# A change to a kernel

A Trainium2 kernel in raw Bass. Each change is traced through the code before it is run; then its result is given, and at the end why.

## The inputs

From the reference program:

~~~python
kernel_name = 'mk_recurrent_d1_jaxref_r8_2f67fb'
~~~

The reference program's inputs, by name, type and shape:

~~~text
L0_attn_x: float32 [4, 512, 128]
L0_attn_W_dkv: float32 [128, 32]
L0_attn_W_uk: float32 [32, 512]
L0_attn_W_uv: float32 [32, 512]
L0_attn_W_dq: float32 [128, 64]
L0_attn_W_uq: float32 [64, 512]
L0_attn_W_qr: float32 [64, 256]
L0_attn_W_kr: float32 [128, 32]
L0_attn_W_out: float32 [512, 128]
L0_attn_idx_wq: float32 [128, 256]
L0_attn_idx_wk: float32 [128, 64]
L0_attn_idx_w: float32 [4]
L0_attn_raw_delta: float32 [16]
L0_ffn_wqkv: float32 [2, 128, 1536]
L0_ffn_q_scale: float32 [2, 64]
L0_ffn_k_scale: float32 [2, 64]
L0_ffn_wo: float32 [2, 512, 128]
L0_ffn_ln_g: float32 [2, 128]
L0_ffn_ln_b: float32 [2, 128]
L0_ffn_w1: float32 [2, 128, 682]
L0_ffn_b1: float32 [2, 682]
L0_ffn_w2: float32 [2, 341, 128]
L0_ffn_b2: float32 [2, 128]
~~~

## The kernel

This version passes the check below. Parts that the changes do not touch are left out, as marked.

~~~python
from contextlib import ExitStack
import numpy as np
import concourse.bass as bass
from concourse import mybir
B, L, D = 4, 512, 128
P = 128
TILES = L // P
WIN = 64
NW_T = P // WIN
CKV, CQ, ROPE, HALF = 32, 64, 32, 16
HEADS, DH = 8, 64
IDX_HEADS = 4
TOPK = 96
FAR = TOPK - WIN
LAYERS = 2
INNER = HEADS * DH
HID = 341
HCH = [(0, 128), (128, 128), (256, HID - 256)]
PAIRS = HEADS // 2
SLOTS = 2 * WIN
SCALE = float((DH + ROPE) ** -0.5)
NEG = -1.0e30
RB = 8
GR = P // 32
class Columns:
    def __init__(self):
        self.at, self.n = {}, 0
    def add(self, name, width):
        self.at[name] = (self.n, self.n + width)
        self.n += width
def layout():
# ... lines 32 to 42 left out
    w = Columns()
    for name, width in (("dkv4", 128), ("dq", CQ), ("kr4", 128), ("kr4p", 128), ("idxq", IDX_HEADS * DH),
                        ("idxk2", 128), ("qr", 256), ("qrp", 256), ("qkv", LAYERS * 3 * INNER),
                        ("rot", LAYERS * 2 * INNER), ("wo", LAYERS * 4 * D), ("w1", LAYERS * 2 * HID),
# ... lines 47 to 54 left out
def constants():
    c, r, _, _ = layout()
    a = np.zeros((P, c.n), np.float32)
    def put(name, v):
        a[:, c.at[name][0]:c.at[name][1]] = v
    p = np.arange(P)
    put("ident", np.eye(P))
    put("pair_ones", (p[:, None] // DH == np.arange(2)[None, :]))
    put("mean_ones", 1.0 / D)
    put("centre", np.eye(P) - 1.0 / D)
    put("istack", (p[:, None] % 32 == np.arange(32)[None, :]) & (p[:, None] < 96))
    t = np.arange(L, dtype=np.float32)
    half = np.arange(0, DH, 2, dtype=np.float32)
    inv = (1.0 / np.float32(10000.0) ** (half / np.float32(DH))).astype(np.float32)
    fr = (t[:, None] * inv[None, :]).astype(np.float32).astype(np.float64)
    fr = np.concatenate([fr, fr], 1)
    base = (half.astype(np.float64) + 0.4 * DH) / (1.4 * DH)
    power = (t.astype(np.float64) - L // 2) / float(WIN // 2)
    sc = base[None, :] ** power[:, None]
    sc = np.concatenate([sc, sc], 1)
    sg = np.where(np.arange(DH) < DH // 2, -1.0, 1.0)
    for name, f in (("cos_q", np.cos(fr) * sc * 8.0), ("sin_q", np.sin(fr) * sc * 8.0 * sg),
                    ("cos_k", np.cos(fr) / sc), ("sin_k", np.sin(fr) / sc * sg)):
        put(name, np.tile(f.T, (2, 1)))
# ... lines 79 to 83 left out
    for name, q in (("tab_a", pos), ("tab_b", np.where(pos < WIN, pos, 2 * pos - (WIN - 1)))):
        put(name + "_c", np.cos(th[:, None] * q[None, :]))
        put(name + "_s", np.sin(th[:, None] * q[None, :]) * sgn[:, None])
    m, s = (p % WIN)[:, None], np.arange(SLOTS)[None, :]
    first = (p < WIN)[:, None]
    f = (s >= m) & (s <= m + WIN)
# ... lines 90 to 117 left out
    def __init__(self, full):
        self.full, self.jobs, self.read = full, {}, None
    def start(self, pe, job, read, count):
        assert job not in self.jobs, job
        self.jobs[job] = len(self.jobs) + 1
        if self.read:
            pe.wait_ge(*self.read)
        self.read = (read, count)
    def more(self, job):
        self.jobs[job] = len(self.jobs) + 1
    def nth(self, job):
        return self.jobs[job]
class Signals:
    def __init__(self, make):
        self.of_project, self.of_latents, self.of_attend = [], [], []
        group = self.of_project
        def sem(name):
            group.append(make(name))
            return group[-1]
        def full(program):
            return [sem(f"{program}_{r}_full") for r in "xyzwu"]
# ... lines 139 to 153 left out
        self.rn_ready = sem("rn_ready")
        self.zeroed = sem("zeroed")
        self.parts_ready = sem("parts_ready")
        self.ab_ready = sem("ab_ready")
        self.k_ready = sem("k_ready")
        self.v_ready = sem("v_ready")
        self.masked_ready = sem("masked_ready")
# ... lines 161 to 229 left out
def project(nc, b, k, scope):
    F, U32 = mybir.dt.float32, mybir.dt.uint32
    ALU, ACT, AX = mybir.AluOpType, mybir.ActivationFunctionType, mybir.AxisListType
    a, C, W = k.sems, k.C, k.W
    def sb(name, shape, dt=F):
        return k.sb(name, shape, dt, scope)
    def far_width(i):
        return WIN + P * i
    far_at = [sum(far_width(j) for j in range(i)) for i in range(TILES + 1)]
    stats, mv, std, rstd = sb("stats", [P, TILES, 6]), sb("mv", [P, TILES, 2]), sb("std", [P, TILES]), sb("rstd", [P, TILES])
    qiT, kiZ = sb("qiT", [P, 2, L]), sb("kiZ", [P, 2, L])
    relu = sb("relu", [P, 2, 2, far_at[TILES]])
    score, best = sb("score", [P, 2, L]), sb("best", [P, FAR])
    idx_u, idx_f, idx_t = sb("idx_u", [P, FAR], U32), sb("idx_f", [P, FAR]), sb("idx_t", [P, FAR])
    hT = sb("hT", [P, WIN + L])
    sq, rn = sb("sq", [P, 2, L]), sb("rn", [P, L])
    root, rnorm = sb("root", [P, 2, PAIRS, TILES, 2]), sb("rnorm", [P, 2, PAIRS, TILES, 2])
    pa, pb = sb("pa", [P, 2, L]), sb("pb", [P, 2, L])
    ab, qT, kZ = sb("ab", [P, PAIRS, L]), sb("qT", [P, PAIRS, L]), sb("kZ", [P, PAIRS, 2, WIN + L])
    v = sb("v", [P, NW_T, TILES, INNER])
    S = sb("S", [P, TILES, HEADS, SLOTS])
    nmax, nbias = sb("nmax", [P, TILES, HEADS]), sb("nbias", [P, TILES, HEADS])
    rsum, rrec = sb("rsum", [P, TILES, HEADS]), sb("rrec", [P, TILES, HEADS])
    pT, oT = sb("pT", [P, 2, HEADS, P]), sb("oT", [P, PAIRS, L])
    x1, x2 = sb("x1", [P, 1 + L]), sb("x2", [P, 1 + L])
    xn = pT[:, 0, 0:TILES, :]
    spare = S[:, :, :, :].rearrange("p i h s -> p (i h s)").rearrange("p (n t) -> p n t", t=L)
    lnr, hn, gl, hid = spare[:, 0, :], spare[:, 1, :], spare[:, 3:5, :], spare[:, 5:8, :]
    rX, rY, rZ, rW, rU = (Region(full) for full in a.project_full)
    rk_wide = S[:, 0:2, :, :].rearrange("p a h s -> p (a h s)").rearrange("p (c i f) -> p c i f", c=PAIRS, i=TILES)
    def pair(n):
        return (k.X, rX) if n % 2 == 0 else (k.Y, rY)
    def sums(n):
        return (k.Ub, rU) if n < PAIRS else (k.Z[:, 0, :], rZ)
    def spread(c):
        return (k.Wb, rW) if c % 2 == 0 else (k.Ub, rU)
    def half(par):
        return slice(DH * par, DH * par + DH)
    def tile(i):
        return slice(i * P, (i + 1) * P)
    K, Q = 0, 1
    with nc.Block() as block:
        @block.tensor
        def _(pe):
            mm = nc.tensor.matmul
            rZ.start(pe, "xnT", a.xnT_ready, 1)
            pe.wait_ge(a.xn_ready, TILES)
            for i in range(TILES):
                last = nc.tensor.transpose(k.Z[:, 0, tile(i)], xn[:, i, :], C("ident"))
            last.then_inc(rZ.full, 1)
            pe.wait_ge(a.xnT_ready, 1)
            rY.start(pe, "ki", a.ki_ready, 1)
            mm(k.Y[:, 0, :], W("idxk2"), k.xnT[:, WIN:], start=True, stop=True).then_inc(rY.full, 1)
            rX.start(pe, "qi", a.qi_ready, 1)
            for c in range(2):
                last = mm(k.X[:, c, :], W("idxq", c * P, P), k.xnT[:, WIN:], start=True, stop=True)
            last.then_inc(rX.full, 1)
            pe.wait_ge(a.zeroed, 1)
            pe.wait_ge(a.ki_ready, 1)
            pe.wait_ge(a.qi_ready, 1)
# ... lines 290 to 297 left out
            def qk(l, n):
                c, which = n % PAIRS, 1 - n // PAIRS
                reg, r = pair(n)
                r.start(pe, f"qk{l}.{n}", a.parts_ready, 8 * l + n + 1)
                mm(reg[:, 0, :], W("qkv", l * 3 * INNER + which * INNER + c * P, P), hT[:, WIN:], start=True, stop=True)
                mm(reg[:, 1, :], W("rot", l * 2 * INNER + which * INNER + c * P, P), hT[:, WIN:],
                   start=True, stop=True).then_inc(r.full, 1)
            def square_sums(l, n):
                reg, r = sums(n)
                if n % PAIRS == 0:
                    r.start(pe, f"ss{l}.{n}", a.root_ready, 2 * l + 1 + n // PAIRS)
                else:
                    r.more(f"ss{l}.{n}")
                pe.wait_ge(a.sq_ready, 8 * l + n + 1)
                for i in range(TILES):
                    at = (n % PAIRS * TILES + i) * 2
                    last = mm(reg[:, at:at + 2], sq[:, n % 2, tile(i)], C("pair_ones"), start=True, stop=True)
                last.then_inc(r.full, 1)
            def spread_k(l, c):
                reg, r = spread(c)
                r.start(pe, f"rk{l}.{c}", a.k_ready, PAIRS * l + c + 1)
                pe.wait_ge(a.rn_ready, 2 * l + 1)
                for i in range(TILES):
                    last = mm(reg[:, tile(i)], rk_wide[:, c, i, :], C("ident"), start=True, stop=True)
                last.then_inc(r.full, 1)
            def values(l, i):
                rZ.start(pe, f"v{l}.{i}", a.v_ready, TILES * l + i + 1)
                for par in range(2):
                    at = WIN + i * P - WIN * (1 - par)
                    last = mm(k.Z[:, par, :], hT[:, at:at + P], W("qkv", l * 3 * INNER + 2 * INNER, INNER),
                              start=True, stop=True)
                last.then_inc(rZ.full, 1)
            def scores(l, i):
                reg, r = pair(i)
                r.start(pe, f"s{l}.{i}", a.masked_ready, TILES * l + i + 1)
                for h in range(HEADS):
                    for w in range(NW_T):
                        t0 = i * P + w * WIN
                        last = mm(reg[64 * w:64 * w + 64, h // 4, (h % 4) * P:(h % 4 + 1) * P],
                                  qT[:, h // 2, t0:t0 + WIN], kZ[:, h // 2, h % 2, t0:t0 + SLOTS], start=True, stop=True)
                last.then_inc(r.full, 1)
            def prob_T(l, i):
                rZ.start(pe, f"t{l}.{i}", a.pT_ready, TILES * l + i + 1)
                pe.wait_ge(a.prob_normed, TILES * l + i + 1)
                for h in range(HEADS):
                    last = nc.tensor.transpose(k.Z[:, h // 4, (h % 4) * P:(h % 4 + 1) * P], S[:, i, h, :], C("ident"))
                last.then_inc(rZ.full, 1)
            def weigh_values(l, i):
                rW.start(pe, f"o{l}.{i}", a.o_ready, TILES * l + i + 1)
                pe.wait_ge(a.pT_ready, TILES * l + i + 1)
                for h in range(HEADS):
                    for w in range(NW_T):
                        last = mm(k.Wb[64 * (h % 2):64 * (h % 2) + 64, (h // 2) * P + w * WIN:(h // 2) * P + (w + 1) * WIN],
                                  v[:, w, i, h * DH:(h + 1) * DH], pT[:, i % 2, h, w * WIN:(w + 1) * WIN],
                                  start=True, stop=True)
                last.then_inc(rW.full, 1)
            def project_heads(l, i):
                if i == 0:
                    rU.start(pe, f"wo{l}.{i}", a.x1_ready, l + 1)
                else:
                    rU.more(f"wo{l}.{i}")
                pe.wait_ge(a.o_ready, TILES * l + i + 1)
                for c in range(PAIRS):
                    last = mm(k.Ub[:, tile(i)], W("wo", (l * PAIRS + c) * D, D), oT[:, c, tile(i)],
                              start=(c == 0), stop=(c == PAIRS - 1))
                last.then_inc(rU.full, 1)
            for l in range(LAYERS):
                pe.wait_ge(a.hT_ready, 2 * l + 1)
                for n in range(8):
                    qk(l, n)
                    if n:
                        square_sums(l, n - 1)
# ... lines 370 to 374 left out
                pe.wait_ge(a.ab_ready, 8 * l + 8)
                pe.wait_ge(a.k_ready, PAIRS * (l + 1))
                scores(l, 0)
                scores(l, 1)
# ... lines 379 to 409 left out
                rU.start(pe, f"down{l}", a.x2_ready, l + 1)
                for j, (off, n) in enumerate(HCH):
                    pe.wait_ge(a.hid_ready, 3 * l + j + 1)
                    last = mm(k.Ub, W("w2", (l * 3 + j) * D, D, rows=n), hid[0:n, j, :], start=(j == 0), stop=(j == 2))
                last.then_inc(rU.full, 1)
        @block.sync
        def _(sp):
            sp.wait_ge(a.far_idx_ready, 1)
            for g in range(GR):
                sp.dma_start(k.scratch.rearrange("r (i g t) -> g r i t", g=GR, t=32)[g],
                             k.idx_h[32 * g:32 * g + 32, :, :]).then_inc(a.far_idx_stored, 16)
            sp.wait_ge(a.far_idx_stored, 16 * GR)
        @block.gpsimd
        def _(pool):
            for s in a.of_attend:
                nc.gpsimd.sem_clear(s)
            for par in range(2):
                nc.gpsimd.memset(kiZ[half(1 - par), par, :], 0.0)
            for par in range(2):
                nc.gpsimd.memset(kZ[half(1 - par), :, par, :], 0.0)
                last = nc.gpsimd.memset(kZ[half(par), :, par, 0:WIN], 0.0)
            last.then_inc(a.zeroed, 1)
            pool.wait_ge(a.zeroed, 1)
            nc.gpsimd.tensor_copy(k.x_in[:, :, :], k.x_next[:, :, :]).then_inc(a.x_kept, 1)
            pool.wait_ge(a.x_kept, 1)
            for l in range(LAYERS):
                for n in range(8):
                    pool.wait_ge(a.parts_ready, 8 * l + n + 1)
                    dst = ab[:, n, :] if n < PAIRS else qT[:, n - PAIRS, :]
                    nc.gpsimd.tensor_tensor(dst, pa[:, n % 2, :], pb[:, n % 2, :], ALU.add).then_inc(a.ab_ready, 1)
                for i in range(TILES):
                    pool.wait_ge(a.recip_ready, TILES * l + i + 1)
                    nc.gpsimd.tensor_tensor(S[:, i, :, :], S[:, i, :, :],
                                            rrec[:, i, :].unsqueeze(2).broadcast_to([P, HEADS, SLOTS]),
                                            ALU.mult).then_inc(a.prob_normed, 1)
        @block.scalar
        def _(act):
            op = nc.scalar.activation
            act.wait_ge(a.var_ready, 1)
            op(std[:, :], mv[:, :, 1], ACT.Sqrt, bias=C("eps")).then_inc(a.std_ready, 1)
            act.wait_ge(rZ.full, rZ.nth("xnT"))
            op(k.xnT[:, WIN:], k.Z[:, 0, :], ACT.Copy).then_inc(a.xnT_ready, 1)
            act.wait_ge(rY.full, rY.nth("ki"))
            act.wait_ge(a.zeroed, 1)
            for par in range(2):
                last = op(kiZ[half(par), par, :], k.Y[half(par), 0, :], ACT.Copy)
            last.then_inc(a.ki_ready, 1)
            act.wait_ge(rX.full, rX.nth("qi"))
# ... lines 458 to 463 left out
            def squares(l, n):
                reg, r = pair(n)
                act.wait_ge(r.full, r.nth(f"qk{l}.{n}"))
                if n >= 2:
                    r = sums(n - 2)[1]
                    act.wait_ge(r.full, r.nth(f"ss{l}.{n - 2}"))
                elif l:
                    act.wait_ge(rZ.full, rZ.nth(f"ss{l - 1}.{6 + n}"))
                    act.wait_ge(rY.full, rY.nth(f"var{l - 1}"))
                op(sq[:, n % 2, :], reg[:, 0, :], ACT.Square).then_inc(a.sq_ready, 1)
            def norms(l, which):
                reg, r = sums(PAIRS * which)
                act.wait_ge(r.full, r.nth(f"ss{l}.{PAIRS * which + PAIRS - 1}"))
                if l:
                    act.wait_ge(a.rn_ready, 2 * (l - 1) + which + 1)
                op(root[:, which, :, :, :].rearrange("p c i e -> p (c i e)"), reg[:, 0:PAIRS * TILES * 2],
                   ACT.Sqrt).then_inc(a.root_ready, 1)
            def exps(l, i):
                act.wait_ge(a.nbias_ready, TILES * l + i + 1)
                for h in range(HEADS):
                    last = op(S[:, i, h, :], S[:, i, h, :], ACT.Exp, bias=nbias[:, i, h:h + 1],
                              scale=rnorm[:, Q, h // 2, i, h % 2:h % 2 + 1], accum_out=rsum[:, i, h:h + 1])
                last.then_inc(a.prob_ready, 1)
            def copy_v(l, i):
                act.wait_ge(rZ.full, rZ.nth(f"v{l}.{i}"))
                op(v[:, :, i, :], k.Z, ACT.Copy).then_inc(a.v_ready, 1)
            def copy_pT(l, i):
                act.wait_ge(rZ.full, rZ.nth(f"t{l}.{i}"))
                if i >= 2:
                    act.wait_ge(a.o_ready, TILES * l + i - 1)
                op(pT[:, i % 2, :, :], k.Z.rearrange("p a (h t) -> p (a h) t", h=4), ACT.Copy).then_inc(a.pT_ready, 1)
            for l in range(LAYERS):
                for n in range(8):
                    squares(l, n)
                    if n == PAIRS:
                        norms(l, K)
                norms(l, Q)
                copy_v(l, 0)
                for i in range(TILES - 1):
                    exps(l, i)
# ... lines 504 to 507 left out
                if l == LAYERS - 1:
                    act.wait_ge(rZ.full, rZ.nth("kr"))
                    op(k.soft_kr[:, :, :], k.Z, ACT.Abs).then_inc(a.kr_abs, 1)
                    act.wait_ge(a.kr_abs, 1)
                    op(k.soft_kr[:, :, :], k.soft_kr[:, :, :], ACT.Exp, scale=-1.0).then_inc(a.kr_exp, 1)
                    act.wait_ge(a.kr_exp, 1)
                    op(k.soft_kr[:, :, :], k.soft_kr[:, :, :], ACT.Ln, bias=1.0).then_inc(a.kr_log, 1)
# ... lines 515 to 518 left out
                act.wait_ge(a.lnh_ready, l + 1)
                op(rn[:, :], lnr, ACT.Exp, scale=-0.5).then_inc(a.rstdh_ready, 1)
                for j, (off, n) in enumerate(HCH):
                    reg, r = pair(j)
# ... lines 523 to 529 left out
        def _(dve):
            ve = nc.vector
            step = [0]
            def link(ins):
                step[0] += 1
                ins.then_inc(a.dve_step, 1)
                dve.wait_ge(a.dve_step, step[0])
# ... lines 537 to 548 left out
            for i in range(TILES):
                ve.tensor_scalar(xn[:, i, :], k.x_next[:, i, :], mv[:, i, 0:1], rstd[:, i:i + 1], ALU.subtract,
                                 ALU.mult).then_inc(a.xn_ready, 1)
            def sum_heads(i):
                n, at = far_width(i), slice(far_at[i], far_at[i + 1])
                out = score[:, i % 2, 0:n]
                dve.wait_ge(a.relu_ready, 2 * i + 2)
                link(ve.tensor_scalar(out, relu[:, 0, 0, at], W("idxw", 0, 1), None, ALU.mult))
                for h in range(1, IDX_HEADS):
                    link(ve.scalar_tensor_tensor(out, relu[:, h // 2, h % 2, at], W("idxw", h, 1), out, ALU.mult, ALU.add))
                c0 = max(n - P, 0)
                link(ve.tensor_tensor(score[:, i % 2, c0:n], score[:, i % 2, c0:n], C("far_mask")[:, P - (n - c0):], ALU.add))
            def next_best(i, q):
                n, e = far_width(i), slice(8 * q, 8 * q + 8)
                out = score[:, i % 2, 0:n]
                link(ve.max(best[:, e], out))
                link(ve.max_index(idx_u[:, e], best[:, e], out))
                if q < FAR // 8 - 1:
                    link(ve.match_replace(out, best[:, e], out, -3.0e38))
            def keep_indices(i):
                link(ve.tensor_copy(idx_f[:, :], idx_u[:, :]))
                if i == 0:
                    link(ve.tensor_tensor(idx_f[:, :], idx_f[:, :], C("keep0"), ALU.mult))
                    link(ve.tensor_tensor(idx_f[:, :], idx_f[:, :], C("fill0"), ALU.add))
                link(ve.transpose(idx_t[:, :], idx_f[:, :]))
                ins = ve.tensor_copy(k.idx_h[:, i, :], idx_t[:, :])
                if i < TILES - 1:
                    link(ins)
                else:
                    ins.then_inc(a.far_idx_ready, 1)
            def shift_tokens(src, off):
                link(ve.tensor_copy(hT[0:64, WIN:], src[0:64, off:off + L]))
                ve.tensor_copy(hT[64:128, WIN:], src[64:128, off - 1:off - 1 + L]).then_inc(a.hT_ready, 1)
            def parts(l, n):
                reg, r = pair(n)
                which = n // PAIRS
                cos, sin = (("cos_k", "sin_k"), ("cos_q", "sin_q"))[which]
                dve.wait_ge(r.full, r.nth(f"qk{l}.{n}"))
                if 8 * l + n >= 2:
                    dve.wait_ge(a.ab_ready, 8 * l + n - 1)
                link(ve.scalar_tensor_tensor(pb[:, n % 2, :], reg[:, 1, :], W("qks", 4 * l + 2 * (1 - which) + 1, 1), C(sin),
                                             ALU.mult, ALU.mult))
                dve.wait_ge(a.sq_ready, 8 * l + n + 1)
                ve.scalar_tensor_tensor(pa[:, n % 2, :], reg[:, 0, :], W("qks", 4 * l + 2 * (1 - which), 1), C(cos),
                                        ALU.mult, ALU.mult).then_inc(a.parts_ready, 1)
            def inverse_norms(l, which):
                dve.wait_ge(a.root_ready, 2 * l + which + 1)
                r = rnorm[:, which, :, :, :]
                link(ve.tensor_scalar(r, root[:, which, :, :, :], 1.0e-12, None, ALU.max))
                if which == Q:
                    ve.reciprocal(r, r).then_inc(a.rn_ready, 1)
                else:
                    link(ve.reciprocal(r, r))
                    ve.tensor_copy(rk_wide.rearrange("p c i (e f) -> p (c i e) f", e=2),
                                   r.rearrange("p c i e -> p (c i e)").unsqueeze(2).broadcast_to([P, PAIRS * TILES * 2, DH])
                                   ).then_inc(a.rn_ready, 1)
            def norm_k(l, c):
                dve.wait_ge(a.ab_ready, 8 * l + c + 1)
                reg, r = spread(c)
                dve.wait_ge(r.full, r.nth(f"rk{l}.{c}"))
                link(ve.tensor_tensor(kZ[half(0), c, 0, WIN:], ab[half(0), c, :], reg[half(0), :], ALU.mult))
                ve.tensor_tensor(kZ[half(1), c, 1, WIN:], ab[half(1), c, :], reg[half(1), :], ALU.mult).then_inc(a.k_ready, 1)
            def mask_max(l, i):
                reg, r = pair(i)
                dve.wait_ge(r.full, r.nth(f"s{l}.{i}"))
                ve.tensor_tensor(S[:, i, :, :], reg.rearrange("p a (h s) -> p (a h) s", h=4),
                                 C("mask_f0" if i == 0 else "mask_f").unsqueeze(1).broadcast_to([P, HEADS, SLOTS]),
                                 ALU.add).then_inc(a.masked_ready, 1)
                dve.wait_ge(a.masked_ready, TILES * l + i + 1)
                ve.tensor_reduce(nmax[:, i, :], S[:, i, :, :], AX.X, ALU.max, negate=True).then_inc(a.max_ready, 1)
                dve.wait_ge(a.max_ready, TILES * l + i + 1)
                ve.tensor_tensor(nbias[:, i, :].rearrange("p (c e) -> p c e", e=2),
                                 nmax[:, i, :].rearrange("p (c e) -> p c e", e=2), rnorm[:, Q, :, i, :],
                                 ALU.mult).then_inc(a.nbias_ready, 1)
            def recips(l, i):
                dve.wait_ge(a.prob_ready, TILES * l + i + 1)
                ve.reciprocal(rrec[:, i, :], rsum[:, i, :]).then_inc(a.recip_ready, 1)
            def copy_v(l, i):
                dve.wait_ge(rZ.full, rZ.nth(f"v{l}.{i}"))
                ve.tensor_copy(v[:, :, i, :], k.Z).then_inc(a.v_ready, 1)
            def copy_o(l, i):
                dve.wait_ge(rW.full, rW.nth(f"o{l}.{i}"))
                ve.tensor_copy(oT[:, :, tile(i)], k.Wb.rearrange("p (c t) -> p c t", c=PAIRS)).then_inc(a.o_ready, 1)
            x, off = k.xnT, WIN
            dve.wait_ge(a.xnT_ready, 1)
            for l in range(LAYERS):
                shift_tokens(x, off)
                for n in range(8):
                    parts(l, n)
                    if n == 0:
                        sum_heads(2 * l)
# ... lines 640 to 681 left out
                dve.wait_ge(a.rstdh_ready, l + 1)
                ve.tensor_tensor(hn, k.X[:, 0, :], rn[:, :], ALU.mult).then_inc(a.hn_ready, 1)
                for j, (o, n) in enumerate(HCH):
                    reg, r = pair(j)
                    dve.wait_ge(r.full, r.nth(f"up{l}.{j} linear"))
                    dve.wait_ge(a.gelu_ready, 3 * l + j + 1)
                    ve.scalar_tensor_tensor(hid[0:n, j, :], reg[0:n, 1, :], W("b1a", 3 * l + j, 1, rows=n),
                                            gl[0:n, j % 2, :], ALU.add, ALU.mult).then_inc(a.hid_ready, 1)
                dve.wait_ge(rU.full, rU.nth(f"down{l}"))
                ve.scalar_tensor_tensor(x2[:, 1:], k.Ub, W("b2", l, 1), x1[:, 1:], ALU.add, ALU.add).then_inc(a.x2_ready, 1)
                dve.wait_ge(a.x2_ready, l + 1)
                x, off = x2, 1
def latents(nc, b, k, scope):
    F, BF = mybir.dt.float32, mybir.dt.bfloat16
    ALU, ACT = mybir.AluOpType, mybir.ActivationFunctionType
    a, C, W = k.sems, k.C, k.W
    def sb(name, shape, dt=F):
        return k.sb(name, shape, dt, scope)
# ... lines 700 to 707 left out
    def tile(i):
        return slice(i * P, (i + 1) * P)
    def soft_region(n):
        return ((k.Z, rZ), (k.Y, rY))[n]
    def rank_region(j):
        return (k.Y, rY) if j == 2 else (k.X, rX)
    def split_job(kind, c):
        if kind == "value":
            return k.ckvS[:, :, 1, :], [k.CX[:, :, 32 * q:32 * q + 32] for q in range(3)], (a.ckvs_ready, 1)
        if kind == "rank":
            reg, r = rank_region(c)
            return (reg.rearrange("p a (r d) -> p (a r) d", d=32), [k.XR[:, c, :, 32 * q:32 * q + 32] for q in range(3)],
                    (r.full, r.nth(f"xr{c}")))
        if kind == "content":
            return qcT[:, c, :], [q3s[:, 0, c, q, :] for q in range(3)], (a.qc_ready, c + 1)
        return qa[:, c, :], [q3s[:, 1, c, q, :] for q in range(3)], (a.qa_ready, c + 1)
# ... lines 724 to 726 left out
    def lo_count(s):
        return len([i for i in range(s + 1) if i not in pool_lo])
    def rest_of(s):
        kind = order[s][0]
        if kind == "value":
            return rest[:, s, 0:TILES * 32].rearrange("p (i d) -> p i d", d=32)
        if kind == "rank":
            return rest[:, s, :].rearrange("p (r d) -> p r d", d=32)
        return rest[:, s, 0:L]
    with nc.Block() as block:
# ... lines 737 to 740 left out
            def turn_ranks(j):
                reg, r = rank_region(j)
                r.start(pe, f"xr{j}", a.rest_ready, order.index(("rank", j)) + 1)
                for e in range(2):
                    last = mm(reg[:, e, :], k.soft_kr[32:64, 0, tile(j)], k.rot_tab[:, e * 512:(e + 1) * 512],
                              start=True, stop=True)
                last.then_inc(r.full, 1)
# ... lines 748 to 772 left out
        def _(act):
            op = nc.scalar.activation
            def magnitude(n):
                reg, r = soft_region(n)
                act.wait_ge(r.full, r.nth(f"qr{n}"))
                op(mag[:, n, :, :], reg, ACT.Abs).then_inc(a.abs_ready, 1)
            def exponential(n):
                act.wait_ge(a.abs_ready, n + 1)
                op(mag[:, n, :, :], mag[:, n, :, :], ACT.Exp, scale=-1.0).then_inc(a.expn_ready, 1)
            def logarithm(n):
                act.wait_ge(a.expn_ready, n + 1)
                op(mag[:, n, :, :], mag[:, n, :, :], ACT.Ln, bias=1.0).then_inc(a.log_ready, 1)
            def hi(s):
                src, dst, ready = split_job(*order[s])
                act.wait_ge(*ready)
                op(dst[0], src, ACT.Copy).then_inc(a.hi_ready, 1)
            def mid(s):
                act.wait_ge(a.rest_ready, s + 1)
                op(split_job(*order[s])[1][1], rest_of(s), ACT.Copy).then_inc(a.mid_ready, 1)
# ... lines 792 to 812 left out
            mid(len(order) - 1)
        @block.gpsimd
        def _(pool):
            tt = nc.gpsimd.tensor_tensor
            def products(values, tab):
                tt(pprod[:, :, :], values, k.C2(tab), ALU.mult).then_inc(a.pool_prod, 1)
            pool.wait_ge(a.keys_zeroed, 1)
            products(k.soft_kr[:, :, :], "tab_a")
# ... lines 821 to 826 left out
            def lo(s):
                pool.wait_ge(a.mid_ready, s + 1)
                _, dst, _ = split_job(*order[s])
                tt(dst[2], rest_of(s), dst[1], ALU.subtract).then_inc(a.lo_pool, 1)
                pool.wait_ge(a.lo_pool, pool_lo.index(s) + 1)
# ... lines 832 to 844 left out
        def _(dve):
            ve = nc.vector
            step = [0]
            def link(ins):
                step[0] += 1
                ins.then_inc(a.l_step, 1)
                dve.wait_ge(a.l_step, step[0])
            def copy_content(c):
                bank, r = ((7, rU), (6, rW))[c]
                dve.wait_ge(r.full, r.nth(f"qc{c}"))
                for e in range(2):
                    ve.tensor_copy(k.q_loc[0:64, 2 * c + e, :], k.PS[64 * e:64 * e + 64, bank, :])
                ve.tensor_copy(qcT[:, c, :], k.PS[:, bank, :]).then_inc(a.qc_ready, 1)
            def softplus(n):
                reg, r = soft_region(n)
                dve.wait_ge(a.log_ready, n + 1)
                ve.scalar_tensor_tensor(soft[:, n, :, :], reg, 0.0, mag[:, n, :, :], ALU.max,
                                        ALU.add).then_inc(a.soft_ready, 1)
                dve.wait_ge(a.soft_ready, n + 1)
            def rotate(dst, n, done):
                link(ve.tensor_tensor(prod[:, :, :], soft[:, n, :, :], k.C2("tab_a"), ALU.mult))
                ve.tensor_tensor(dst, prod[:, 0, :], prod[:, 1, :], ALU.add).then_inc(done, 1)
            def take_hi(s):
                dve.wait_ge(a.hi_ready, s + 1)
                src, dst, _ = split_job(*order[s])
                ve.tensor_tensor(rest_of(s), src, dst[0], ALU.subtract).then_inc(a.rest_ready, 1)
            def lo(s):
                if s in pool_lo:
                    return
                dve.wait_ge(a.mid_ready, s + 1)
                _, dst, _ = split_job(*order[s])
                ve.tensor_tensor(dst[2], rest_of(s), dst[1], ALU.subtract).then_inc(a.lo_ready, 1)
# ... lines 877 to 899 left out
        def _(sp):
            for n, loaded in enumerate((a.idx_loaded0, a.idx_loaded1)):
                sp.dma_start(k.idxb[:, n, :].rearrange("p (r t) -> p r t", r=RB),
                             k.scratch[n * RB:(n + 1) * RB, 0:P].partition_broadcast(P)).then_inc(loaded, 16)
            for kind, name in enumerate(("content", "rope")):
                for c in range(2):
                    sp.wait_ge(a.lo_ready, lo_count(order.index((name, c))))
                    sp.dma_start(k.q_scratch[kind, :, c * P:(c + 1) * P, :].rearrange("q p t -> p q t"),
                                 q3s[:, kind, c, :, :]).then_inc(a.q3_stored, 16)
            sp.wait_ge(a.q3_stored, 64)
def attend(nc, b, k, scope):
    F, BF, FH = mybir.dt.float32, mybir.dt.bfloat16, mybir.dt.float16
    ALU, ACT, AX = mybir.AluOpType, mybir.ActivationFunctionType, mybir.AxisListType
    a, C, W = k.sems, k.C, k.W
    def sb(name, shape, dt=F):
        return k.sb(name, shape, dt, scope)
    QTR = FAR // RB
    NF = TILES * QTR
    OCT = 4
    idxb = k.idxb
    onehot = sb("onehot", [P, 2, TILES, RB * P], BF)
    KC, KR = sb("KC", [96, 2, 32, P], BF), sb("KR", [96, 2, 32, P], BF)
    q3 = sb("q3", [96, 2, 24, P], BF)
    V = sb("V", [P, 2, 32, CKV])
    J = SLOTS + FAR
    SC = sb("SC", [P, 2, HEADS, J])
    SN = k.xnT[:, WIN:WIN + 256].rearrange("p (h t) -> p h t", h=HEADS)
    PN = k.xnT[:, WIN + 256:WIN + 512].rearrange("p (h t) -> p h t", h=HEADS)
    nmax, bias = sb("jmax", [P, 2, HEADS]), sb("jbias", [P, 2, HEADS])
    rsum, rrec = sb("jsum", [P, 2, HEADS]), sb("jrec", [P, 2, HEADS])
    PT = sb("PT", [P, HEADS, P])
    PB = sb("PB", [P, 32, GR, HEADS])
    OT = k.soft_kr[0:CKV, :, :]
# ... lines 933 to 935 left out
    def quad_region(i, o):
        if i < TILES - 1:
            return k.X, rX
        return (k.Y, rY) if o % 2 == 0 else (k.Z, rZ)
    def tile(i):
        return slice(i * P, (i + 1) * P)
    with nc.Block() as block:
        @block.tensor
        def _(pe):
# ... lines 945 to 960 left out
            def local_scores(i):
                rX.start(pe, f"ls{i}", a.lmasked, i + 1)
                for h in range(HEADS):
                    c, s0 = h // 4, (h % 4) * P
                    for w in range(NW_T):
                        t0 = i * P + w * WIN
                        out = k.X[64 * w:64 * w + 64, c, s0:s0 + P]
                        last = mm(out, k.q_loc[:, h // 2, t0:t0 + WIN], k.key[:, h % 2, t0:t0 + SLOTS], start=True, stop=True)
                last.then_inc(rX.full, 1)
            def far_scores(i, o):
# ... lines 971 to 982 left out
            def probs_T(i):
                rX.start(pe, f"lt{i}", a.jpT_ready, i + 1)
                pe.wait_ge(a.jnormed, i + 1)
                for h in range(HEADS):
                    last = nc.tensor.transpose(k.X[:, h // 4, (h % 4) * P:(h % 4 + 1) * P], SC[:, i % 2, h, 0:SLOTS], C("ident"))
                last.then_inc(rX.full, 1)
            def weigh(i):
# ... lines 990 to 1003 left out
            def project_out(i):
                rW.start(pe, f"so{i}", a.fT_ready, i + 1)
                pe.wait_ge(a.oT_ready, i + 1)
                heads = OT[:, :, :].rearrange("p a (t g h) -> p h g (a t)", g=GR, h=HEADS)
                for h in range(HEADS):
                    last = mm(k.Ub[:, 0:P], k.mo[:, h * D:(h + 1) * D], heads[:, h, :, :],
                              start=(h == 0), stop=(h == HEADS - 1))
                last.then_inc(rW.full, 1)
            def turn_back(i):
                rW.start(pe, f"fin{i}", a.out_ready, i + 1)
                pe.wait_ge(a.fT_ready, i + 1)
                nc.tensor.transpose(k.Wb[:, 0:P], fT[:, :], C("ident")).then_inc(rW.full, 1)
# ... lines 1016 to 1039 left out
        def _(sp):
            loads, stores = (a.idx_loaded0, a.idx_loaded1), (a.out_stored0, a.out_stored1)
            def load_q3(i, kinds=(0, 1)):
                if i:
                    sp.wait_ge(a.far_ready, OCT * i)
                for kind in kinds:
                    for part in range(3):
                        sp.dma_start(q3[32 * part:32 * part + 32, kind, :, :],
                                     k.q_scratch[kind, :, :, tile(i)].rearrange("q (c d) t -> d (q c) t", d=32)
                                     ).then_inc(a.q3_loaded, 16)
            def load_idx(n):
                i, q = n // QTR, n % QTR
                if n >= 2:
                    sp.wait_ge(a.onehot_ready, n - 1)
                sp.dma_start(idxb[:, n % 2, :].rearrange("p (r t) -> p r t", r=RB),
                             k.scratch[q * RB:(q + 1) * RB, tile(i)].partition_broadcast(P)).then_inc(loads[n % 2], 16)
            def store(i):
                sp.wait_ge(a.out_ready, i + 1)
                sp.dma_start(k.out_d[bass.ds(b, 1), tile(i), :].rearrange("a p d -> (a p) d"), o_sb[:, i % 2, :]).then_inc(stores[i % 2], 16)
# ... lines 1059 to 1076 left out
            sp.wait_ge(a.x_loaded, 16)
        @block.gpsimd
        def _(pool):
            for s in a.of_project + a.of_latents:
                nc.gpsimd.sem_clear(s)
            nc.gpsimd.memset(PB[:, :, :, :], 0.0).then_inc(a.blocks_zeroed, 1)
            for i in range(TILES - 1):
                pool.wait_ge(a.jrecip_ready, i + 1)
                nc.gpsimd.tensor_tensor(SC[:, i % 2, :, :], SC[:, i % 2, :, :],
                                        rrec[:, i % 2, :].unsqueeze(2).broadcast_to([P, HEADS, J]), ALU.mult).then_inc(a.jnormed, 1)
        @block.scalar
        def _(act):
            op = nc.scalar.activation
            def keep_content(n):
                i, q = n // QTR, n % QTR
                act.wait_ge(rZ.full, rZ.nth(f"gc{n}"))
                op(KC[:, i % 2, :, :].rearrange("p t (g r) -> p t g r", g=GR)[:, :, :, q * RB:(q + 1) * RB],
                   k.Z[0:96, :, :].rearrange("p a (r g t) -> p t g (a r)", g=GR, t=32), ACT.Copy).then_inc(a.kc_ready, 1)
            def keep_values(i, o):
                reg, r = quad_region(i, o)
                act.wait_ge(r.full, r.nth(f"fs{i}.{o}"))
                if o == 0 and i >= 2:
                    act.wait_ge(rW.full, rW.nth(f"pv{i - 2}"))
                op(V[:, i % 2, 8 * o:8 * o + 8, :], reg.rearrange("p a (q c) -> p (a q) c", c=P)[:, :, 96:P],
                   ACT.Copy).then_inc(a.vfar_ready, 1)
            def exps(i):
                act.wait_ge(a.bias_ready, i + 1)
                for h in range(HEADS):
                    last = op(SC[:, i % 2, h, :], SC[:, i % 2, h, :], ACT.Exp, bias=bias[:, i % 2, h:h + 1], scale=SCALE,
                              accum_out=rsum[:, i % 2, h:h + 1])
                last.then_inc(a.jprob_ready, 1)
            def copy_PT(i):
                act.wait_ge(rX.full, rX.nth(f"lt{i}"))
                op(PT[:, :, :], k.X.rearrange("p a (h t) -> p (a h) t", h=4), ACT.Copy).then_inc(a.jpT_ready, 1)
            def copy_OT(i):
                act.wait_ge(rW.full, rW.nth(f"pv{i}"))
                op(OT[:, :, :], O2[0:CKV, :, :], ACT.Copy).then_inc(a.oT_ready, 1)
# ... lines 1114 to 1128 left out
        def _(dve):
# ... lines 1130 to 1132 left out
            def link(ins):
                step[0] += 1
                ins.then_inc(a.d_step, 1)
                dve.wait_ge(a.d_step, step[0])
            def one_hots(n):
                i = n // QTR
                dve.wait_ge(loads[n % 2], 16 * (n // 2 + 1))
                for j in range(i + 1):
                    last = ve.tensor_scalar(onehot[:, n % 2, j, :], idxb[:, n % 2, :], C("iota")[:, j:j + 1], None, ALU.is_equal)
                last.then_inc(a.onehot_ready, 1)
            def keep_rope(n):
                i, q = n // QTR, n % QTR
                dve.wait_ge(rY.full, rY.nth(f"gr{n}"))
                ve.tensor_copy(KR[:, i % 2, :, :].rearrange("p t (g r) -> p t g r", g=GR)[:, :, :, q * RB:(q + 1) * RB],
                               k.Y[0:96, :, :].rearrange("p a (r g t) -> p t g (a r)", g=GR, t=32)).then_inc(a.kr_far_ready, 1)
            def mask_local(i):
                dve.wait_ge(rX.full, rX.nth(f"ls{i}"))
                ve.tensor_tensor(SC[:, i % 2, :, 0:SLOTS], k.X.rearrange("p a (h s) -> p (a h) s", h=4),
                                 C("mask_a0" if i == 0 else "mask_a").unsqueeze(1).broadcast_to([P, HEADS, SLOTS]),
                                 ALU.add).then_inc(a.lmasked, 1)
            def take_scores(i, o):
                reg, r = quad_region(i, o)
                dve.wait_ge(r.full, r.nth(f"fs{i}.{o}"))
                dve.wait_ge(a.vfar_ready, OCT * i + o + 1)
                for g in range(GR):
                    part = reg[32 * g:32 * g + 32, :, :].rearrange("p a (q c) -> p (a q) c", c=P)[:, :, 0:96]
                    part = part.rearrange("p q (k h g) -> p q h k g", k=3, g=GR)[:, :, :, :, g]
                    last = ve.tensor_reduce(SN[32 * g:32 * g + 32, :, 8 * o:8 * o + 8].rearrange("p h t -> p t h"),
                                            part, AX.X, ALU.add)
                last.then_inc(a.far_ready, 1)
            def join_max(i):
                dve.wait_ge(a.far_ready, OCT * (i + 1))
                ve.transpose(SC[:, i % 2, :, SLOTS:J], SN).then_inc(a.joined, 1)
                dve.wait_ge(a.joined, i + 1)
                dve.wait_ge(a.lmasked, i + 1)
                ve.tensor_reduce(nmax[:, i % 2, :], SC[:, i % 2, :, :], AX.X, ALU.max, negate=True).then_inc(a.jmax_ready, 1)
                dve.wait_ge(a.jmax_ready, i + 1)
                ve.tensor_scalar(bias[:, i % 2, :], nmax[:, i % 2, :], SCALE, None, ALU.mult).then_inc(a.bias_ready, 1)
            def recips(i):
                dve.wait_ge(a.jprob_ready, i + 1)
                ve.reciprocal(rrec[:, i % 2, :], rsum[:, i % 2, :]).then_inc(a.jrecip_ready, 1)
            def spread_blocks(i):
                dve.wait_ge(a.jnormed, i + 1)
                link(ve.transpose(PN, SC[:, i % 2, :, SLOTS:J]))
                if i:
                    dve.wait_ge(a.oT_ready, i)
                else:
                    dve.wait_ge(a.blocks_zeroed, 1)
                for g in range(GR):
                    e = slice(32 * g, 32 * g + 32)
                    last = ve.tensor_copy(PB[e, :, g, :], PN[e, :, :].rearrange("p h t -> p t h"))
                last.then_inc(a.blocks_ready, 1)
            def gate_out(i):
                dve.wait_ge(rW.full, rW.nth(f"so{i}"))
                ve.tensor_tensor(fT[:, :], k.Ub[:, 0:P], k.gate[:, tile(i)], ALU.mult).then_inc(a.fT_ready, 1)
            def add_residual(i):
                dve.wait_ge(rW.full, rW.nth(f"fin{i}"))
                if i >= 2:
                    dve.wait_ge(stores[i % 2], 16 * (i // 2))
                ve.tensor_tensor(o_sb[:, i % 2, :], k.Wb[:, 0:P], k.x_in[:, i, :], ALU.add).then_inc(a.out_ready, 1)
# ... lines 1193 to 1220 left out
            ve.tensor_tensor(SC[:, (TILES - 1) % 2, :, :], SC[:, (TILES - 1) % 2, :, :],
                             rrec[:, (TILES - 1) % 2, :].unsqueeze(2).broadcast_to([P, HEADS, J]), ALU.mult).then_inc(a.jnormed, 1)
            spread_blocks(TILES - 1)
            gate_out(TILES - 1)
            add_residual(TILES - 1)
def build(nc, x_d, const_d, rot_d, weights_d, setup_d, scratch, q_scratch, out_d):
    F, BF, FH, U32 = mybir.dt.float32, mybir.dt.bfloat16, mybir.dt.float16, mybir.dt.uint32
    ALU, ACT, AX = mybir.AluOpType, mybir.ActivationFunctionType, mybir.AxisListType
    cc, rr, ww, ss = layout()
    top = ExitStack()
    with top:
        def sb(name, shape, dt=F, ctx=top):
            return ctx.enter_context(nc.sbuf_tensor(name, shape, dt))
        def sem(name):
            return top.enter_context(nc.semaphore(name))
# ... lines 1236 to 1247 left out
        def C(name, rows=P):
            return consts[0:rows, cc.at[name][0]:cc.at[name][1]]
        def C2(tab):
            s = cc.at[tab + "_c"][0]
            return consts[:, s:s + 2 * L].rearrange("p (a t) -> p a t", a=2)
        def W(name, lo=0, width=None, r0=0, rows=P):
            s = ww.at[name][0] + lo
            return wts[r0:r0 + rows, s:(ww.at[name][1] if width is None else s + width)]
        PS = top.enter_context(nc.psum_tensor("PS", [P, 8, 512], F))
        X, Y, Z, Wb, Ub = PS[:, 0:2, :], PS[:, 2:4, :], PS[:, 4:6, :], PS[:, 6, :], PS[:, 7, :]
        loaded, setup_pe, setup_act, setup_dve = (sem(n) for n in ("loaded", "setup_pe", "setup_act", "setup_dve"))
        with ExitStack() as scope:
# ... lines 1260 to 1263 left out
            def S(name, lo, width):
                s = ss.at[name][0] + lo
                return setw[0:64, s:s + width]
            with nc.Block() as block:
                @block.sync
                def _(sp):
                    sp.dma_start(consts[:, :], const_d).then_inc(loaded, 16)
                    sp.dma_start(wts[:, :], weights_d).then_inc(loaded, 16)
                    sp.dma_start(setw[:, :], setup_d).then_inc(loaded, 16)
                    sp.dma_start(rots[CKV:, :], rot_d).then_inc(loaded, 16)
                    sp.dma_start(x_next[:, :, :], x_d[0:1, :, :].rearrange("a (i p) d -> p (a i) d", p=P)).then_inc(loaded, 16)
                @block.tensor
                def _(pe):
# ... lines 1277 to 1283 left out
                    for l in range(LAYERS):
                        for j, (off, n) in enumerate(HCH):
                            for half in range(2):
                                at = (3 * l + j) * 2 + half
                                last = nc.tensor.matmul(PS[0:n, 1, at:at + 1],
# ... lines 1289 to 1292 left out
                def _(act):
                    act.wait_ge(loaded, 80)
                    nc.scalar.activation(sig[:, 0:1], W("delta"), ACT.Sigmoid).then_inc(setup_act, 1)
                    act.wait_ge(setup_act, 1)
                    nc.scalar.activation(sig[:, 1:2], sig[:, 0:1], ACT.Sin, bias=C("negpi"),
                                         scale=float(2 * np.pi)).then_inc(setup_act, 1)
                    nc.scalar.activation(sig[:, 2:3], sig[:, 0:1], ACT.Sin, scale=float(np.pi)).then_inc(setup_act, 1)
                @block.vector
                def _(dve):
                    n = [0]
                    def link(ins):
                        n[0] += 1
                        ins.then_inc(setup_dve, 1)
                        dve.wait_ge(setup_dve, n[0])
# ... lines 1307 to 1336 left out
        k.sb, k.C, k.W, k.PS, k.X, k.Y, k.Z, k.Wb, k.Ub = sb, C, W, PS, X, Y, Z, Wb, Ub
# ... lines 1338 to 1356 left out
def kernel(**inputs):
# ... lines 1358 to 1364 left out
    def rows(m, n=P):
        return np.concatenate([m, np.zeros((n - m.shape[0],) + m.shape[1:], np.float32)], 0) if m.shape[0] < n else m
    def swap(m, h):
        s = m.reshape(m.shape[:-1] + (-1, 2, h))
        return s[..., ::-1, :].reshape(m.shape)
    def col(m):
        return np.ascontiguousarray(m.T)
    def chunks(m):
        return rows(m, 3 * P).reshape(3, P).T
# ... lines 1374 to 1393 left out
    def by_head(m, width):
        return m.reshape(m.shape[0], HEADS, width).transpose(2, 1, 0).reshape(width, -1)
# ... lines 1396 to 1402 left out
    aps = {n: nc.dram_tensor(n, m.shape, dt, kind="ExternalInput").ap() for n, m in arrays.items()}
    out = nc.dram_tensor("out", (B, L, D), dt, kind="ExternalOutput").ap()
    idx_scratch = nc.dram_tensor("idx_scratch", (FAR, L), mybir.dt.float16).ap()
    q_scratch = nc.dram_tensor("q_scratch", (2, 3, HEADS * 32, L), mybir.dt.bfloat16).ap()
# ... lines 1407 to 1410 left out
~~~

## The check

Each version is built for the chip and then run in the instruction-level simulator with its race detector on. The run must end, and the outputs must be finite and agree with the reference within bounds. A version can fail by a data race, a semaphore race, a deadlock, NaN or inf, wrong values, a read of memory that it has not written, or a refusal by the build. The simulator fills memory that was never written with NaN and refuses most reads of bytes that still belong to an earlier tile. The race detector takes semaphore waits and drains, with what follows from them, as order. Queue order serves between TensorE's matmuls and transposes, except in the row-tile case below; on another engine it does not order a compute instruction's write after an earlier compute instruction's read, whatever the distance. It also counts as data races, when nothing orders them, two engines on one PSUM bank and 32-partition quadrant, reads included; two matmuls from different row tiles of one tiling mode into one bank and quadrant; and two Pool instructions in which different Q7 cores both read or both write the same 16 partitions, the cores being counted from each operand's start partition. A wait on an engine's compute instruction covers its earlier compute instructions. Most reads of SBUF or PSUM bytes last written under another tensor's name are refused, padding included.

## Change 1, to the kernel above

~~~diff
--- before.py
+++ after.py
@@ -245,7 +245,7 @@
     sq, rn = sb("sq", [P, 2, L]), sb("rn", [P, L])
     root, rnorm = sb("root", [P, 2, PAIRS, TILES, 2]), sb("rnorm", [P, 2, PAIRS, TILES, 2])
     pa, pb = sb("pa", [P, 2, L]), sb("pb", [P, 2, L])
-    ab, qT, kZ = sb("ab", [P, PAIRS, L]), sb("qT", [P, PAIRS, L]), sb("kZ", [P, PAIRS, 2, WIN + L])
+    ab, qT, kN = sb("ab", [P, PAIRS, L]), sb("qT", [P, PAIRS, L]), sb("kN", [P, PAIRS, WIN + L])
     v = sb("v", [P, NW_T, TILES, INNER])
     S = sb("S", [P, TILES, HEADS, SLOTS])
     nmax, nbias = sb("nmax", [P, TILES, HEADS]), sb("nbias", [P, TILES, HEADS])
@@ -263,6 +263,8 @@
         return (k.Ub, rU) if n < PAIRS else (k.Z[:, 0, :], rZ)
     def spread(c):
         return (k.Wb, rW) if c % 2 == 0 else (k.Ub, rU)
+    def slot_of(h):
+        return PAIRS * (h % 2) + h // 2
     def half(par):
         return slice(DH * par, DH * par + DH)
     def tile(i):
@@ -330,11 +332,12 @@
             def scores(l, i):
                 reg, r = pair(i)
                 r.start(pe, f"s{l}.{i}", a.masked_ready, TILES * l + i + 1)
-                for h in range(HEADS):
+                for c in range(PAIRS):
                     for w in range(NW_T):
                         t0 = i * P + w * WIN
-                        last = mm(reg[64 * w:64 * w + 64, h // 4, (h % 4) * P:(h % 4 + 1) * P],
-                                  qT[:, h // 2, t0:t0 + WIN], kZ[:, h // 2, h % 2, t0:t0 + SLOTS], start=True, stop=True)
+                        for par in range(2):
+                            last = mm(reg[64 * w:64 * w + 64, par, c * P:(c + 1) * P],
+                                      qT[half(par), c, t0:t0 + WIN], kN[half(par), c, t0:t0 + SLOTS], start=True, stop=True)
                 last.then_inc(r.full, 1)
             def prob_T(l, i):
                 rZ.start(pe, f"t{l}.{i}", a.pT_ready, TILES * l + i + 1)
@@ -348,7 +351,7 @@
                 for h in range(HEADS):
                     for w in range(NW_T):
                         last = mm(k.Wb[64 * (h % 2):64 * (h % 2) + 64, (h // 2) * P + w * WIN:(h // 2) * P + (w + 1) * WIN],
-                                  v[:, w, i, h * DH:(h + 1) * DH], pT[:, i % 2, h, w * WIN:(w + 1) * WIN],
+                                  v[:, w, i, h * DH:(h + 1) * DH], pT[:, i % 2, slot_of(h), w * WIN:(w + 1) * WIN],
                                   start=True, stop=True)
                 last.then_inc(rW.full, 1)
             def project_heads(l, i):
@@ -426,8 +429,7 @@
             for par in range(2):
                 nc.gpsimd.memset(kiZ[half(1 - par), par, :], 0.0)
             for par in range(2):
-                nc.gpsimd.memset(kZ[half(1 - par), :, par, :], 0.0)
-                last = nc.gpsimd.memset(kZ[half(par), :, par, 0:WIN], 0.0)
+                last = nc.gpsimd.memset(kN[half(1 - par), :, 0:WIN], 0.0)
             last.then_inc(a.zeroed, 1)
             pool.wait_ge(a.zeroed, 1)
             nc.gpsimd.tensor_copy(k.x_in[:, :, :], k.x_next[:, :, :]).then_inc(a.x_kept, 1)
@@ -482,7 +484,7 @@
                 act.wait_ge(a.nbias_ready, TILES * l + i + 1)
                 for h in range(HEADS):
                     last = op(S[:, i, h, :], S[:, i, h, :], ACT.Exp, bias=nbias[:, i, h:h + 1],
-                              scale=rnorm[:, Q, h // 2, i, h % 2:h % 2 + 1], accum_out=rsum[:, i, h:h + 1])
+                              scale=rnorm[:, Q, h % PAIRS, i, h // PAIRS:h // PAIRS + 1], accum_out=rsum[:, i, h:h + 1])
                 last.then_inc(a.prob_ready, 1)
             def copy_v(l, i):
                 act.wait_ge(rZ.full, rZ.nth(f"v{l}.{i}"))
@@ -606,8 +608,7 @@
                 dve.wait_ge(a.ab_ready, 8 * l + c + 1)
                 reg, r = spread(c)
                 dve.wait_ge(r.full, r.nth(f"rk{l}.{c}"))
-                link(ve.tensor_tensor(kZ[half(0), c, 0, WIN:], ab[half(0), c, :], reg[half(0), :], ALU.mult))
-                ve.tensor_tensor(kZ[half(1), c, 1, WIN:], ab[half(1), c, :], reg[half(1), :], ALU.mult).then_inc(a.k_ready, 1)
+                ve.tensor_tensor(kN[:, c, WIN:], ab[:, c, :], reg, ALU.mult).then_inc(a.k_ready, 1)
             def mask_max(l, i):
                 reg, r = pair(i)
                 dve.wait_ge(r.full, r.nth(f"s{l}.{i}"))
@@ -617,8 +618,8 @@
                 dve.wait_ge(a.masked_ready, TILES * l + i + 1)
                 ve.tensor_reduce(nmax[:, i, :], S[:, i, :, :], AX.X, ALU.max, negate=True).then_inc(a.max_ready, 1)
                 dve.wait_ge(a.max_ready, TILES * l + i + 1)
-                ve.tensor_tensor(nbias[:, i, :].rearrange("p (c e) -> p c e", e=2),
-                                 nmax[:, i, :].rearrange("p (c e) -> p c e", e=2), rnorm[:, Q, :, i, :],
+                ve.tensor_tensor(nbias[:, i, :].rearrange("p (e c) -> p e c", e=2),
+                                 nmax[:, i, :].rearrange("p (e c) -> p e c", e=2), rnorm[:, Q, :, i, :].rearrange("p c e -> p e c"),
                                  ALU.mult).then_inc(a.nbias_ready, 1)
             def recips(l, i):
                 dve.wait_ge(a.prob_ready, TILES * l + i + 1)
~~~

### Trace

1. The hunks, in order.
 - Allocation: `kZ` [P, PAIRS, 2, WIN+L] becomes `kN` [P, PAIRS, WIN+L].
 - A helper `slot_of(h) = PAIRS*(h%2) + h//2` is new.
 - `scores`: loops over c, w, par; stationary and moving operands are half-partition slices; output goes to bank `par` of X or Y, column block c.
 - `weigh_values`: `pT` is indexed by `slot_of(h)`.
 - Pool: the `kZ` memsets become two memsets of `kN[half(1 - par), :, 0:WIN]`.
 - `exps`: the scale index becomes `h % PAIRS`, `h // PAIRS`.
 - `norm_k`: two half-partition products, one of them linked, become one full product; `k_ready` is still incremented once.
 - `mask_max`: the nbias views become (e c), with `rnorm` permuted.

2. Space. The old tensor took 4*2*576*4 = 18432 bytes per partition and the new one takes 9216. The scope shrinks, so no sum is needed. Later tensors move to lower addresses, but none is renamed.

3. Are all bytes of `kN` written before the first read? The memset with par=0 covers partitions 64-127, columns 0:64, and par=1 covers 0-63. `last` is the second, and it carries `zeroed`; a wait on it covers the earlier memsets. PE has `pe.wait_ge(a.zeroed, 1)` long before `scores`. Columns 64:576 come from `kN[:, c, WIN:]` on all 128 partitions for c=0..3, and PE runs `pe.wait_ge(a.k_ready, PAIRS * (l + 1))` before `scores(l, 0)`. The last window read is i=3, w=1: t0=448, columns 448:576, the exact end. Every byte has its writer under the name `kN`.

4. Do the Pool memsets clash between Q7 cores? The two `kN` memsets touch disjoint partitions, and against `kiZ` they touch other bytes. Each operand starting at 64 maps its cores the same way as the other operand starting at 64. No two of these instructions write the same bytes. The following `tensor_copy` comes after `pool.wait_ge(a.zeroed, 1)`.

5. Is the contraction still the same? Pair c holds head 2c on partitions 0-63 and head 2c+1 on 64-127, since the old `kZ` kept half(0) at index 0 and half(1) at index 1 and zeroed the rest. The old matmul with K=128 added 64 zero products; the new one has K=64 on `half(par)` of `qT` and `kN`. Head 5: c=2, par=1, partitions 64-127 of both. Operand shapes are [64, 64] stationary and [64, 128] moving, output [64, 128]. The sums agree.

6. Is the matmul legal? Both operands start at partition 0 or 64, and the output starts at 64w, so the tiles are (0,0), (0,64), (64,0), (64,64) of size 64x64. The Trainium skill (Advanced Engine Details and Errata) says the array can tile to four 64x64 tiles, and its tensor-engine page takes the row from where the operands start and the column from the output. The output is 128 fp32 columns, within one bank. Legal by those rules.

7. Do different row tiles meet in one bank and quadrant? Row tile 0 (par=0) writes `reg[..., 0, ...]`, row tile 64 (par=1) writes `reg[..., 1, ...]`. For i=0 those are banks 0 and 1; for i=1 (Y) banks 2 and 3; i=2 returns to X. Row tile 0 always gets the even bank, row tile 64 the odd one. Column order c, w inside a bank gives disjoint columns or quadrants, in one row tile. With the old mapping `h // 4` both row tiles would have shared a bank; the index `par` is what separates them.

8. Does `start=True` in a shared bank spoil an earlier block? The Trainium skill (PSUM) says `first_mm` clears bits and not data; each block is a group of one matmul, so c=0's finished data stays while c=1 is written.

9. Does the one increment on the last matmul (c=3, w=1, par=1) cover row tile 0's last one? `mask_max` waits on `r.nth(f"s{l}.{i}")` before reading both banks. Reuse of X by `s{l}.2` goes through `r.start`, which waits for `masked_ready` of tile 0 (4l+1). The first job, `s{l}.0` in X, waits for the `parts_ready` of `qk{l}.6`, and `parts` itself waited for `sq_ready`, so the scalar read of X is behind it too. Ordered both ways.

10. `norm_k`. Shapes: `kN[:, c, WIN:]` [128, 512], `ab[:, c, :]` [128, 512], `reg` [128, 512] in one PSUM bank. One PSUM input, one SBUF input, all from partition 0: legal on VectorE. The removed `link` took away a `dve_step` increment and its wait; `step[0]` counts calls, so the remaining numbers stay consistent. Did anything lean on that wait? `mask_max` overwrites `S[:, 0]`, where `rk_wide` lies; the PE reads of `rk_wide` are behind the retained `r.full` wait for `rk{l}.c`, c up to 3. `rnorm[:, Q]`, written by `reciprocal`, is read by nbias after the wait on `max_ready`, whose producer follows the reciprocal on the same engine. Neither needs the lost wait.

11. Write after read in layer 1. `kN` is rewritten by `norm_k(1, c)`; PE's reads of layer 0 ended before the `s0.3` increment that DVE waited for in `mask_max(0, 3)`. Pool rewrites `ab[:, n]` after `parts_ready` 8+n+1, a DVE instruction after `norm_k(0, *)`, so that wait covers the reads. `spread_k(l, 2)` on Wb waits for `k_ready` 4l+1, posted by the single product that read Wb. Count per layer: 4, as before.

12. Slot order. `reg.rearrange("p a (h s) -> p (a h) s", h=4)` gives slot 4a+c = 4*par+c. Head 0 is slot 0, head 1 slot 4, head 5 slot 6, head 7 slot 7; `slot_of` gives 0, 4, 4+2=6, 4+3=7. `exps` on slot 6 takes `rnorm[:, Q, 2, i, 1]`, head 5. nbias slot 6 in (e c) is e=1, c=2, times `rnorm` at c=2, e=1. The permuted view is [P, 2, 4] with steps 1 and 8 inside the row, dim 0 untouched. These three agree.

13. Downstream of slots: `rsum`, `rrec` and Pool's multiply go slot by slot. `prob_T` transposes slot h to Z block h, `copy_pT` keeps that order, and `weigh_values` reads `slot_of(h)` against `v` of head h. Output stays at `64 * (h % 2)`, block `h // 2`, so `oT` keeps head order and "wo" needs no change. The mask is broadcast over slots and does not depend on the head.

14. Left-out lines between the loops of `project` hold the call order of `norm_k` and `mask_max`; the dependences above rest on waits inside the printed functions, apart from program order on DVE.

15. Weighing. No fault was found. The riskiest new access is the pair of row-tiled matmuls in `scores`, closed by `reg[64 * w:64 * w + 64, par, c * P:(c + 1) * P]`, which gives each row tile its own bank. The second risk, the head permutation, closes at `slot_of(h)` in `weigh_values`. The forecast is a pass, with small doubt left for the builder's handling of 64x64 tiles.

Verdict before the run: it passes the check (chance of passing: 90 in 100).

### Result

The version passed the check. It also gave the right result on a Trainium2 chip.

## Why change 1 passed

A near version failed with a data race:

~~~text
RaceCondition: Serialization hazard (Pool instruction with Q7 core 0 writing SBUF partitions 64-79 then Pool instruction with Q7 core 4 writing SBUF partitions 64-79): the earlier instruction is Pool instruction #5 and engine Pool is only synchronized with Pool instructions through #4 when the current instruction issues; two Q7 cores both reading, or both writing, the same 16 SBUF partitions at the same time can corrupt data and hang the Pool engine (seen on trn2 hardware). Make the Pool engine wait for the earlier instruction's completion before it issues the current one.
Earlier instruction:
I-945 :  PL Memset out=[dt.float32@kiZ_set+65536:[[1024, 64], [1, 512]]] mode=Const constant=0 
[cut]
~~~

From that version to this one:

~~~diff
--- before.py
+++ after.py
@@ -429,5 +429,7 @@
             for par in range(2):
                 nc.gpsimd.memset(kiZ[half(1 - par), par, :], 0.0)
-            nc.gpsimd.memset(kN[:, :, 0:WIN], 0.0).then_inc(a.zeroed, 1)
+            for par in range(2):
+                last = nc.gpsimd.memset(kN[half(1 - par), :, 0:WIN], 0.0)
+            last.then_inc(a.zeroed, 1)
             pool.wait_ge(a.zeroed, 1)
             nc.gpsimd.tensor_copy(k.x_in[:, :, :], k.x_next[:, :, :]).then_inc(a.x_kept, 1)
~~~

The easiest place to break was the Pool block. The new `kN` needs its first 64 columns zeroed on all 128 partitions, and one memset over all of them looks natural. The rule comes from the check and the message: two Pool instructions in which different Q7 cores write the same 16 partitions are a race when nothing orders them, with cores counted from the operand's start partition.

The near version's `kN[:, :, 0:WIN]` starts at partition 0, so core 4 writes partitions 64-79. The earlier `kiZ` memset, I-945, starts at 64 (65536 = 64 * 1024), so core 0 writes them. No wait separated the two. The message names I-945 and this pair of cores; its lines on the later instruction are cut, but the full-height memset is the only Pool instruction printed between I-945 and the wait on `zeroed` in which core 4 writes partitions 64-79. Different tensors do not help.

The passing version writes `kN[half(1 - par), :, 0:WIN]`: the halves start at 64 and at 0, as the `kiZ` halves do, so cores 0-3 serve the same partitions in both. The full-height `tensor_copy` into `k.x_in` follows `pool.wait_ge(a.zeroed, 1)`.

The other new hazard, two row tiles in one PSUM bank, is closed by `reg[64 * w:64 * w + 64, par, c * P:(c + 1) * P]`: `par` picks both the row tile and the bank. Sharing a bank there was not run.

The trace in hindsight. The forecast was right. Step 4 met the deciding place and gave the right reason, operands with one start mapping their cores alike; step 7 closed the bank risk. Step 10 is partly false: "overwrites `S[:, 0]`, where `rk_wide` lies". `rk_wide` is taken from `S[:, 0:2]` (2 * 8 * 128 = 2048 values), so c = 2 and 3 lie in `S[:, 1]`; the wait it cites still covers c up to 3. Steps 9, 10 and 11 rest partly on left-out call order, as step 14 admits for DVE; the previous jobs on X and on Wb also depend on it. The result settles the doubt in step 15 about the builder taking 64x64 tiles, and a chip run gave the right result too.

To carry over. When a Pool memset's partition range is reshaped, compare its start partition with those of neighbouring Pool instructions not separated by a wait, even when they write other tensors.
